# A change to a kernel

A Trainium2 kernel in Tile. Each change is traced through the code before it is run; then its result is given, and at the end why.

## The inputs

From the reference program:

~~~python
kernel_name = 'mk_adaln_ffn_d1_seqx_r8_2f0212'
~~~

The reference program's inputs, by name, type and shape:

~~~text
x: float32 [128, 32, 512]
itok_B_78_3631: int32 [128]
L0_cond_log_dt: float32 [32]
L0_cond_C: float32 [32, 64, 2]
L0_cond_log_A_real: float32 [32, 64]
L0_cond_A_imag: float32 [32, 64]
L0_cond_D: float32 [32]
L0_ffn_gate_w: float32 [1376, 512]
L0_ffn_up_w: float32 [1376, 512]
L0_ffn_down_w: float32 [512, 1376]
L0_ffn_gate_w_scale: float32 []
L0_ffn_up_w_scale: float32 []
L0_ffn_down_w_scale: float32 []
L0_ffn_gate_in_scale: float32 []
L0_ffn_up_in_scale: float32 []
L0_ffn_down_in_scale: float32 []
~~~

## The kernel

This version passes the check below. Parts that the changes do not touch are left out, as marked.

~~~python
import itertools
import math
from contextlib import ExitStack
import concourse.bass as bass
import concourse.tile as tile
from concourse import mybir
from concourse._compat import with_exitstack
F32 = mybir.dt.float32
BF16 = mybir.dt.bfloat16
I32 = mybir.dt.int32
U8 = mybir.dt.uint8
U16 = mybir.dt.uint16
F8 = mybir.dt.float8e4
# ... lines 14 to 17 left out
P = 128
# ... lines 19 to 23 left out
def exp_exact(nc, pool, out, x, shape):
# ... lines 25 to 34 left out
    nc.vector.tensor_scalar(b, k, 127.0, 0.0, ALU.add, ALU.max)
    bits = pool.tile(shape, I32, name="ex_bits")
    nc.vector.tensor_scalar(bits, b, 255.0, 2.0**23, ALU.min, ALU.mult)
    nc.vector.scalar_tensor_tensor(out, p, 1.0, bits.bitcast(F32), ALU.add, ALU.mult)
def less_turns(nc, out, k, x):
    yield nc.vector.tensor_scalar(k, x, 0.5 / math.pi, None, ALU.mult)
    for o, c in ((x, TWO_PI_1), (out, TWO_PI_2)):
        yield nc.vector.scalar_tensor_tensor(o, k, -c, x, ALU.mult, ALU.add)
@with_exitstack
def ssm_fp8_ffn(
    ctx: ExitStack,
    tc: tile.TileContext,
    xT: bass.AP,
    lens: bass.AP,
    ssm: bass.AP,
    gateT: bass.AP,
    upT: bass.AP,
    downT: bass.AP,
    scales: bass.AP,
    xb: list[bass.AP],
    outs: list[bass.AP],
):
    nc = tc.nc
    L, H, B = xT.shape
    N = ssm.shape[0] // 2
    I = gateT.shape[1]
    LC = L // P
    IC = (I + P - 1) // P
    IP = IC * P
    NA, NB = 16, 32
    HG = 4
    T = HG * B
    G = H // HG
    assert 2 * N == P and B == P and NA * NB == L and H % HG == 0
# ... lines 69 to 103 stand in the diff
    FI = I // P
    def load_gate_up(w, src, i0, i1, queue=nc.sync):
        return queue.dma_start(w[:, :, i0:i1], src[:, i0:i1].rearrange("(c p) i -> p c i", p=P))
    def load_down(i0, i1, queue=nc.sync):
        if i0 < FI:
            queue.dma_start(
                dw[:, i0 : min(i1, FI), :],
                downT[i0 * P : min(i1, FI) * P, :].rearrange("(c p) l -> p c l", p=P),
            )
        if i1 > FI:
# ... lines 114 to 127 stand in the diff
    spare = kg.tile([P, 1], F32, name="spare")
    warm = kg.tile([P, 1], F32, name="warm")
    nc.gpsimd.memset(warm, 0.0)
    still = kg.tile([P, 512], BF16, name="still")
    nc.gpsimd.memset(still, 0.0)
    idx_i = kg.tile([P, NK], I32, name="idx_i")
    nc.gpsimd.iota(idx_i[:, 0:NA], pattern=[[-NB, NA]], base=NB * (NA - 1), channel_multiplier=0)
    nc.gpsimd.iota(idx_i[:, NC:], pattern=[[-1, NB]], base=NB - 1, channel_multiplier=0)
    idx = kg.tile([P, NK], F32, name="idx")
    nc.gpsimd.tensor_copy(idx[:, 0:NA], idx_i[:, 0:NA])
    nc.gpsimd.tensor_copy(idx[:, NC:], idx_i[:, NC:])
    nc.gpsimd.memset(idx[:, NA:NC], 0.5)
    sign = kg.tile([P, 1], F32, name="sign")
    nc.gpsimd.memset(sign[0:N], 1.0)
    nc.gpsimd.memset(sign[N:P], -1.0)
    half_pi = kg.tile([P, 1], F32, name="half_pi")
    nc.gpsimd.memset(half_pi, math.pi / 2)
    upper = kg.tile([P, 1], F32, name="upper")
    nc.gpsimd.memset(upper[0:N], math.pi / 2)
    nc.gpsimd.memset(upper[N:P], 0.0)
# ... lines 148 to 154 stand in the diff
    def after(done):
        return tc.issue_after(done.ins)
    exp_there = table(AF.Exp, warm)
    SH = [P, H]
    def small(name, shape=SH):
        return kg.tile(shape, F32, name=name)
    aim, ca, cb = sm[:, 2, :], sm[:, 3, :], sm[:, 4, :]
    den, a2, U, V = small("den"), small("a2"), small("U"), small("V")
    sa, ta, tb = small("sa"), small("ta"), small("tb")
    signs_there = nc.scalar.activation(sa, ca, AF.Copy, scale=sign)
# ... lines 165 to 168 left out
    ex = small("ex", [P, 2, H])
    exp_exact(nc, kg, ex, sm[:, 0:2, :], [P, 2, H])
    dt, are = ex[:, 0, :], ex[:, 1, :]
    wim, wre = small("wim"), small("wre")
    wre_there = nc.vector.scalar_tensor_tensor(wre, are, -1.0, dt, ALU.mult, ALU.mult)
    with after(wre_there):
        nc.vector.tensor_mul(wim, aim, dt)
    def keep_busy(n, there=None):
        nothing = ps.tile([P, 512], F32, name="nothing", tag="gp")
        if there is not None:
            nc.tensor.matmul(nothing[0:NA, 0:NB], idx[:, 0:NA], there, start=True, stop=True)
        for _ in range(n):
            nc.tensor.matmul(nothing, still[:, 0:P], still, start=True, stop=True)
    keep_busy(14)
    keep_busy(12, wim)
    class Powers:
        def __init__(self, n):
            self.n, (self.h0, self.h1) = n, batches[n]
            self.hs = slice(self.h0, self.h1)
            self.H = self.h1 - self.h0
        def tile(self, name, w, shared=True, dtype=F32):
            m = "" if self.n and shared else str(self.n)
            hs = HB if self.n else self.H
            return kg.tile([P, hs, w], dtype, name=name + m, tag=name + m)[:, 0 : self.H, :]
        def angles(self):
            S = [P, self.H, NK]
            ph = self.tile("ph", NK)
            made = nc.vector.tensor_mul(ph, wim[:, self.hs].unsqueeze(2).to_broadcast(S), idx.unsqueeze(1).to_broadcast(S))
            self.ang = self.tile("ang", NC + NK)
            self.cos, self.sin, self.zb = (
                self.ang[:, :, c0:c1] for c0, c1 in ((0, NC), (NC, 2 * NC), (2 * NC, NC + NK))
            )
            yield made
            for done in less_turns(nc, self.ang[:, :, NC:], self.tile("turns", NK, dtype=I32), ph):
                yield done
            for o, r in ((self.cos, self.sin), (self.zb[0:N], self.zb[0:N])):
                yield nc.vector.scalar_tensor_tensor(o, r, -1.0, r, ALU.mult, ALU.min)
# ... lines 206 to 213 left out
        def sines(self, between=lambda: None):
            nc.scalar.activation(self.sin, self.sin, AF.Sin)
            done = nc.scalar.activation(self.cos, self.cos, AF.Sin, bias=half_pi)
            with after(done):
                done = between() or done
            with after(done):
                return nc.scalar.activation(self.zb, self.zb, AF.Sin, bias=upper)
        def coefficients(self):
            sin, cos = self.sin[:, :, NA], self.cos[:, :, NA]
            u, v = U[:, self.hs], V[:, self.hs]
            cm1, sw, e, ere, eim, t1, t2, self.al, self.be = (
                self.tile(name, 1)[:, :, 0] for name in ("cm1", "sw", "e1", "ere", "eim", "t1", "t2", "al", "be")
            )
            yield nc.vector.scalar_tensor_tensor(e, self.mag[:, :, NK - 2], 1.0, th[:, self.hs], ALU.add, ALU.mult)
            yield nc.vector.scalar_tensor_tensor(cm1, sin, -2.0, sin, ALU.mult, ALU.mult)
            yield nc.vector.scalar_tensor_tensor(sw, sin, 2.0, cos, ALU.mult, ALU.mult)
            yield nc.vector.scalar_tensor_tensor(ere, cm1, 1.0, e, ALU.add, ALU.mult)
            yield nc.vector.scalar_tensor_tensor(eim, e, 1.0, sw, ALU.add, ALU.mult)
            yield nc.vector.tensor_add(ere, ere, cm1)
            yield nc.vector.tensor_mul(t1, v, eim)
            yield nc.vector.tensor_mul(t2, u, eim)
            yield nc.vector.tensor_mul(self.al, u, ere)
            yield nc.vector.tensor_mul(self.be, v, ere)
            yield nc.vector.tensor_add(self.al, self.al, t1)
            yield nc.vector.tensor_sub(self.be, self.be, t2)
        def products(self):
            S2, S = [P, self.H, 2, NC], [P, self.H, NA]
            za = self.ang[:, :, 0 : 2 * NC].rearrange("p h (s a) -> p h s a", s=2)
            yield nc.vector.tensor_mul(za, za, self.mag[:, :, 0:NC].unsqueeze(2).to_broadcast(S2))
            yield nc.vector.tensor_mul(self.zb, self.zb, self.mag[:, :, NC:])
# ... lines 244 to 265 stand in the diff
    th = small("th")
    with after(exp_there), after(square_there):
        silu_there = first.magnitudes()
    with after(silu_there):
        first_sines = first.sines(lambda: nc.scalar.activation(th, wre, AF.Tanh, scale=0.5))
    keep_busy(4, th)
    with after(parts_there):
# ... lines 273 to 275 left out
        nc.gpsimd.tensor_mul(tb, cb, are)
        nc.gpsimd.tensor_sub(U, U, ta)
        coeffs_there = nc.gpsimd.tensor_add(V, V, tb)
    with after(turned):
        nc.vector.reciprocal(den, den)
        nc.vector.scalar_tensor_tensor(U, U, 2.0, den, ALU.mult, ALU.mult)
        nc.vector.scalar_tensor_tensor(V, V, 2.0, den, ALU.mult, ALU.mult)
# ... lines 283 to 289 stand in the diff
    same = const.tile([P, 1], F32, name="same")
    with after(first_done):
        nc.vector.reciprocal(inv, sc[:, 3:6])
        nc.vector.scalar_tensor_tensor(nsc, sc[:, 0:3], -1.0, sc[:, 3:6], ALU.mult, ALU.mult)
        nc.vector.tensor_mul(nsc[:, 1:2], nsc[:, 1:2], inv[:, 2:3])
        nc.vector.tensor_scalar(psc, nsc[:, 0:2], -1.0, None, ALU.mult)
        nc.vector.tensor_tensor(same, sc[:, 3:4], sc[:, 4:5], ALU.is_equal)
    ngate, nup, ndown = nsc[:, 0:1], nsc[:, 1:2], nsc[:, 2:3]
    pgate, pup = psc[:, 0:1], psc[:, 1:2]
    lf = const.tile([P, B + 1], F32, name="lf")
    key = kg.tile([P, B + 1], F32, name="key")
    col_i = kg.tile([P, B + 1], I32, name="col_i")
# ... lines 302 to 405 stand in the diff
    fin = chk.tile([P, 2 * G], F32, name="fin")
    big = chk.tile([P, G * NB_Q], F32, name="big")
    low = chk.tile([P, 2 * LC + IC], F32, name="low")
    with after(coeffs_there):
        nc.gpsimd.memset(low, 0.0)
    any_bad = chk.tile([1, 1], I32, name="any_bad")
    ones = chk.tile([P, 1], F32, name="ones")
    with after(coeffs_there):
        nc.gpsimd.memset(ones, 1.0)
    def low_halves(pool):
        n = 0
        for w in (gw, uw, dw):
# ... lines 418 to 428 stand in the diff
        nc.vector.tensor_scalar(ok[:, 0:nf], fin, 3.0e38, None, ALU.is_lt)
        nc.vector.tensor_scalar(ok[:, nf : nf + nb], big, 3.0e38, None, ALU.is_lt)
        nc.vector.tensor_scalar(ok[:, nf + nb : nf + nb + nl], low, 0.0, None, ALU.is_equal)
        nc.vector.tensor_copy(ok[:, nf + nb + nl : nf + nb + nl + 1], same)
        nc.vector.tensor_scalar(ok[:, nf + nb + nl + 1 :], fits[:, 0, :], 0.0, None, ALU.is_gt)
        bad = chk.tile([P, 1], F32, name="bad")
        nc.vector.tensor_reduce(bad, ok, AX.X, ALU.min)
        nc.vector.tensor_scalar(bad, bad, -1.0, 1.0, ALU.mult, ALU.add)
        bp = ps.tile([1, 1], F32, name="bp", tag="cp")
        with after(behind):
            nc.tensor.matmul(bp, ones, bad, start=True, stop=True)
        nc.vector.tensor_scalar(any_bad, bp, 0.0, None, ALU.is_gt)
# ... lines 441 to 483 stand in the diff
                return done
            def quantise(out, v, acc):
                F = v.shape[1]
                m = vp.tile([P, BATCH * T], BF16, name="m", bufs=4)[:, 0:F]
                nc.scalar.activation(m, v, AF.Abs, scale=2.0**20 * (1.0 + 2.0**-6), accum_out=acc)
                yield nc.vector.scalar_tensor_tensor(v, m, 1.5 * 2.0**14, v, ALU.max, ALU.add)
                yield nc.vector.scalar_tensor_tensor(out, m, 1.5 * 2.0**14, v, ALU.max, ALU.subtract)
                yield nc.vector.tensor_scalar(out, out, FP8_MAX, -FP8_MAX, ALU.min, ALU.max)
            STEPS = {1: 1, 2: 2, 3: 1, 5: 1, 6: 1, 7: 1, 9: 1, IC - 1: 1}
            EARLY = firsts[3]
            def gate_up(g, qs, between):
                hq = hp.tile([P, IC, T], BF16, name="hq")
                jobs = []
                todo = itertools.chain.from_iterable(jobs)
                done = multiplied = None
                for b, (i0, i1) in enumerate(zip(firsts, firsts[1:])):
                    F = (i1 - i0) * T
                    v = vp.tile([P, F], F32, name=f"v{i1 - i0}", bufs=2 * (i1 - i0))
                    for i in range(i0, i1):
                        gp = ps.tile([P, T], F32, name="gp")
                        up = ps.tile([P, T], F32, name="up")
                        for o, w in ((gp, gm), (up, um)):
                            o = o.rearrange("p (h n) -> p h n", h=HG)
                            with after(multiplied) if multiplied else ExitStack():
                                for c in range(LC):
                                    multiplied = nc.tensor.matmul(
                                        o[:, :, 0 : CAPS[c]],
                                        w[:, c, i * P : (i + 1) * P],
                                        qs[:, :, OFF[c] : OFF[c] + CAPS[c]],
                                        start=(c == 0),
                                        stop=(c == LC - 1),
                                    )
                        s = vp.tile([P, T], F32, name="s")
# ... lines 517 to 524 left out
                        with after(done):
                            for done in itertools.islice(todo, STEPS.get(i, 0)):
                                pass
                        if i in between:
                            with after(gated), after(done):
                                between[i](hq)
                return hq, multiplied, done, jobs[3:]
            LATE = IC - 2
            class Down:
                def __init__(self, g, hq, xn, units, tags, between=iter(()), some=0):
                    self.g, self.hq, self.xn, self.units, self.tags = g, hq, xn, units, tags
                    self.between, self.some = between, some
                    self.dps = [None] * len(units)
                def multiply(self, n, i0, i1):
                    j, l0, l1 = self.units[n]
                    if not i0:
                        self.dps[n] = ps.tile([P, L], F32, name="dp", tag=self.tags[n])[:, 0 : l1 - l0]
                    for i in range(i0, i1):
                        done = nc.tensor.matmul(
                            self.dps[n],
                            self.hq[:, i, j * B : (j + 1) * B],
                            dm[:, i, l0:l1],
                            start=(i == 0),
                            stop=(i == IC - 1),
                        )
                    return done
                def put_out(self, n):
                    j, l0, l1 = self.units[n]
                    o = self.xn[:, j * L + l0 : j * L + l1]
                    added = nc.vector.scalar_tensor_tensor(o, self.dps[n], ndown, o, ALU.mult, ALU.add)
                    with after(added):
                        list(itertools.islice(self.between, self.some))
                    if self.g == G - 1:
                        nc.gpsimd.indirect_dma_start(outs[self.g + n], at, o, None)
                    elif n == len(self.units) - 1:
# ... lines 560 to 664 stand in the diff
                with after(last):
                    last = d.multiply(2, 0, LATE)
                for n in range(HG):
                    if (g, n) == (G - 2, HG - 1):
                        break
                    with after(last):
                        last = d.multiply(n, LATE if n < 3 else 0, IC)
                    with after(done):
                        done = d.put_out(n)
                if g == 0:
                    with after(sent):
# ... lines 676 to 681 stand in the diff
                with after(done):
                    *_, done = job
            with after(done):
                done = before.put_out(HG - 1)
            for i0, i1 in ((0, EARLY), (EARLY, LATE)):
                for n in range(3):
                    with after(last):
                        last = d.multiply(n, i0, i1)
            for n in range(len(halves)):
                with after(last):
                    last = d.multiply(n, LATE if n < 3 else 0, IC)
                    if n == len(halves) - 2:
                        with after(done):
                            verdict(last)
                d.put_out(n)
    def wide():
        with ExitStack() as arm:
            wp = arm.enter_context(tc.tile_pool(name="wp", bufs=1))
            wp2 = arm.enter_context(tc.tile_pool(name="wp2", bufs=2))
            masks = [wp.tile([P, LC, B], F32, name=f"mask{n}") for n in range(2)]
            for n, m in enumerate(masks):
                build_mask(m, inv[:, n : n + 1])
            def quantise(out, v, F):
                nc.vector.tensor_scalar(v, v, FP8_MAX, -FP8_MAX, ALU.min, ALU.max)
                m = wp2.tile([P, 4 * T], F32, name="wm")
                nc.scalar.activation(m[:, 0:F], v, AF.Copy, scale=2.0**20)
                mi = m.bitcast(I32)[:, 0:F]
                nc.vector.tensor_scalar(mi, mi, 0x7F800000, 0x00400000, ALU.bitwise_and, ALU.bitwise_or)
# ... lines 710 to 725 stand in the diff
                    y = q.rearrange("p c t -> p (c t)")
                    quantise(y, y, LC * T)
                hq = wp.tile([P, IC, T], F32, name="whq")
                for i in range(IC):
                    gp = ps.tile([P, T], F32, name="gp")
                    up = ps.tile([P, T], F32, name="up")
                    for o, w, q in ((gp, gw, qs[0]), (up, uw, qs[1])):
                        for c in range(LC):
                            nc.tensor.matmul(
# ... lines 735 to 738 left out
                                stop=(c == LC - 1),
                            )
                    s = wp2.tile([P, T], F32, name="ws", bufs=1)
                    v = wp2.tile([P, T], F32, name="wv", bufs=1)
                    nc.scalar.activation(s, gp, AF.Silu, scale=ngate)
                    nc.vector.scalar_tensor_tensor(v, up, nup, s, ALU.mult, ALU.mult)
                    quantise(hq[:, i, :], v, T)
                for j in range(HG):
                    dp = ps.tile([P, L], F32, name="dp")
                    for i in range(IC):
                        nc.tensor.matmul(
                            dp,
                            hq[:, i, j * B : (j + 1) * B],
                            dw[:, i, :],
                            start=(i == 0),
                            stop=(i == IC - 1),
                        )
                    o = xn[:, j * L : (j + 1) * L]
                    nc.vector.scalar_tensor_tensor(o, dp, ndown, o, ALU.mult, ALU.add)
# ... lines 758 to 765 left out
def kernel(**inputs):
# ... lines 767 to 790 left out
    B, H, L = a["x"].shape
# ... lines 792 to 800 left out
    xb = [args.pop(f"x{g}") for g in range(len(groups))]
# ... lines 802 to 807 left out
~~~

## The check

Each version is built for the chip and then run in the instruction-level simulator with its race detector on. The run must end, and the outputs must be finite and agree with the reference within bounds. A version can fail by a data race, a semaphore race, a deadlock, NaN or inf, wrong values, a read of memory that it has not written, or a refusal by the build. The simulator fills memory that was never written with NaN and refuses most reads of bytes that still belong to an earlier tile. Tile gives a tile its slot at its first write; tiles of one tag take their slots in the order in which the code first writes them, while other ready work may be reordered; a deadlock over slots is found when the kernel is built.

## Change 1, to the kernel above

~~~diff
--- before.py
+++ after.py
@@ -69,35 +69,20 @@
     CAPS = [B, 124, 84, 40]
     OFF = [sum(CAPS[:c]) for c in range(LC)]
     NQ = sum(CAPS)
-    CHUNKS = [3, 1, 2, 0]
     const = ctx.enter_context(tc.tile_pool(name="const", bufs=1))
     xp = ctx.enter_context(tc.tile_pool(name="xp", bufs=3))
     dram = ctx.enter_context(tc.tile_pool(name="dram", bufs=1, space=bass.MemoryType.DRAM))
     sm = const.tile([P, 6, H], F32, name="sm")
     nc.sync.dma_start(sm, ssm)
-    def chunk_of(g, c):
-        return xT[c * P : (c + 1) * P, g * HG : (g + 1) * HG, :].rearrange("p h b -> p (h b)")
-    def add_chunks(xg):
-        xs = xp.tile([P, T], F32, name="xs", bufs=1)
-        nc.vector.tensor_add(xs, xg[:, 0, :], xg[:, 1, :])
-        return xs
-    def load_sums(g):
-        xs = xp.tile([P, T], F32, name="xs", bufs=1)
-        nc.gpsimd.dma_start(xs, chunk_of(g, 1))
-        return xs, nc.gpsimd.dma_start(xs, chunk_of(g, 0), accum_op=ALU.add)
-    def load_x(g, queue=nc.sync):
-        xg = xp.tile([P, LC, T], F32, name="xg", bufs=1)
-        queue.dma_start(
-            xg.rearrange("p c (h b) -> p c h b", b=B),
-            xT[:, g * HG : (g + 1) * HG, :].rearrange("(c p) h b -> p c h b", p=P),
-        )
-        return xg
+    len_i = const.tile([P, B + 1], I32, name="len_i")
+    nc.scalar.dma_start(len_i[:, 0:B], lens.to_broadcast([P, B]))
+    nc.scalar.dma_start(len_i[:, B:], bass.AP(lens.tensor, lens.offset, [[1, P], [1, 1]]))
     sc = const.tile([P, 6], F32, name="sc")
-    nc.sync.dma_start(sc, scales.to_broadcast([P, 6]))
-    len_i = const.tile([P, B + 1], I32, name="len_i")
-    nc.sync.dma_start(len_i[:, 0:B], lens.to_broadcast([P, B]))
-    nc.sync.dma_start(len_i[:, B:], bass.AP(lens.tensor, lens.offset, [[1, P], [1, 1]]))
-    x0 = load_x(0)
+    nc.scalar.dma_start(sc, scales.to_broadcast([P, 6]))
+    def rows_of_x():
+        return xp.tile([P, HG * L], F32, name="xn")
+    x0 = rows_of_x()
+    nc.sync.dma_start(x0, xb[0])
     gw = const.tile([P, LC, IP], F32, name="gw")
     uw = const.tile([P, LC, IP], F32, name="uw")
     dw = const.tile([P, IC, L], F32, name="dw")
@@ -114,14 +99,14 @@
             queue.dma_start(dw[0 : I - FI * P, FI, :], downT[FI * P :, :])
     I1, I2, IH = 2 * P, 3 * P, 6 * P
     load_gate_up(gw, gateT, 0, I2)
+    load_gate_up(uw, upT, 0, I1)
     ps = ctx.enter_context(tc.tile_pool(name="ps", bufs=2, space=PSUM))
     kg = ctx.enter_context(tc.tile_pool(name="kg", bufs=1))
     HB = 512 // NB
     batches = [(0, HG), (HG, HB), (HB, H)]
     NC = NA + 1
     NK = NC + NB
-    RB, RZ = 2 * P // NB, P // NB
-    NR = 2 * RB + NA
+    NR, RZ = NA, P // NB
     KP = (NR + RZ) * NB
     kpads = [dram.tile([h1 - h0, KP], F32, name=f"kpad{n}") for n, (h0, h1) in enumerate(batches)]
     kts = [kg.tile([NR + RZ, h1 - h0, NB], F32, name=f"kt{n}") for n, (h0, h1) in enumerate(batches)]
@@ -148,7 +133,7 @@
     last = kg.tile([1, NR], F32, name="last")
     nc.gpsimd.memset(last, 0.0)
     nc.gpsimd.memset(last[:, NR - 1 :], 1.0)
-    gas = [kg.tile([P, w, NR + RZ], F32, name=f"ga{n}") for n, w in enumerate((HG, HB))]
+    gas = [kg.tile([P, w, NR], F32, name=f"ga{n}") for n, w in enumerate((HG, HB))]
     nc.gpsimd.memset(kts[0], 0.0)
     def table(func, ready):
         return nc.scalar.activation(spare, ready, func)
@@ -244,22 +229,17 @@
             cos, sin = self.cos[:, :, 0:NA], self.sin[:, :, 0:NA]
             yield nc.vector.tensor_mul(cos, cos, self.al.unsqueeze(2).to_broadcast(S))
             yield nc.vector.tensor_mul(sin, sin, self.be.unsqueeze(2).to_broadcast(S))
-            ga = self.ga = gas[min(self.n, 1)][:, 0 : self.H, :]
-            k0 = NR - NA
-            yield nc.vector.tensor_add(ga[:, :, k0:NR], sin, cos)
-            def pair(c0, step):
-                a = ga[:, :, c0 : c0 + RB]
-                return bass.AP(a.tensor, a.offset, [*a.ap[:-1], [step, 2], a.ap[-1]])
-            yield nc.vector.tensor_sub(pair(0, RB), pair(k0, RB), pair(k0 + RZ, 0))
-        def response(self, behind=None):
+            self.ga = gas[min(self.n, 1)][:, 0 : self.H, :]
+            yield nc.vector.tensor_add(self.ga, sin, cos)
+        def response(self, behind=None, queue=nc.sync):
             kp = ps.tile([NR, self.H, NB], F32, name="kp", tag="dp")
             for j in range(self.H):
-                nc.tensor.matmul(kp[:, j, :], self.ga[:, j, 0:NR], self.zb[:, j, :], start=j == 0, stop=False)
+                nc.tensor.matmul(kp[:, j, :], self.ga[:, j, :], self.zb[:, j, :], start=j == 0, stop=False)
             done = nc.tensor.matmul(kp[:, :, NB - 1], last, sm[0:1, 5, self.hs], start=False, stop=True)
             kt = kts[self.n]
             with after(behind) if behind else ExitStack():
                 copied = nc.vector.tensor_copy(kt[0:NR], kp)
-            written = nc.sync.dma_start(kpads[self.n].rearrange("h (a b) -> a h b", b=NB), kt)
+            written = queue.dma_start(kpads[self.n].rearrange("h (a b) -> a h b", b=NB), kt)
             return done, copied, written
     first = Powers(0)
     *_, turned = first.angles()
@@ -283,7 +263,7 @@
     *_, first_done = *first.coefficients(), *first.products()
     done, copied, _ = first.response()
     with after(done):
-        keep_busy(22)
+        keep_busy(7)
     inv = const.tile([P, 3], F32, name="inv")
     nsc = const.tile([P, 3], F32, name="nsc")
     psc = const.tile([P, 2], F32, name="psc")
@@ -302,104 +282,75 @@
     col_f = kg.tile([P, B + 1], F32, name="col_f")
     row_i = const.tile([P, LC], I32, name="row_i")
     row_f = const.tile([P, LC], F32, name="row_f")
-    l_i = kg.tile([P, L], I32, name="l_i")
-    mask = const.tile([P, L], U8, name="mask")
+    mask = const.tile([P, NQ], U8, name="mask")
     limits = kg.tile([P, 2, LC - 1], F32, name="limits")
     fits = const.tile([P, 2, LC - 1], F32, name="fits")
     own = lf[:, B:]
-    shared = [const.tile([P, 2, P], F32, name=f"shared{n}") for n in range(HG)]
-    many = kg.tile([P, 1], F32, name="many")
-    with after(first_done):
-        nc.vector.memset(many, float(B))
+    lengths = kg.tile([P, P], F32, name="lengths")
+    number = kg.tile([P, 1], F32, name="number")
+    eye = const.tile([P, P], F32, name="eye")
     with after(coeffs_there):
         nc.gpsimd.tensor_scalar(lf, len_i, 0.0, float(L), ALU.max, ALU.min)
         nc.gpsimd.iota(col_i[:, 0:B], pattern=[[-1, B]], base=B - 1, channel_multiplier=0)
         nc.gpsimd.iota(col_i[:, B:], pattern=[[0, 1]], base=B - 1, channel_multiplier=-1)
         nc.gpsimd.tensor_copy(col_f, col_i)
-        for t in shared:
-            nc.gpsimd.memset(t[:, 1, :], 0.0)
-        gpsimd_there = nc.gpsimd.tensor_scalar(key, lf, many, None, ALU.mult)
-    with after(gpsimd_there):
-        nc.gpsimd.tensor_add(key, key, col_f)
-        for s, c in enumerate(CHUNKS):
-            nc.gpsimd.iota(l_i[:, s * P : (s + 1) * P], pattern=[[-1, P]], base=(c + 1) * P - 1, channel_multiplier=0)
-        mask_there = nc.gpsimd.tensor_scalar(mask, l_i, own, 255.0, ALU.is_lt, ALU.mult)
+        nc.gpsimd.iota(row_i, pattern=[[P, LC]], base=P - 1, channel_multiplier=-1)
+        nc.gpsimd.tensor_copy(row_f, row_i)
+        nc.gpsimd.tensor_scalar(number, col_f[:, B:], -1.0, B - 1.0, ALU.mult, ALU.add)
+        lengths_there = nc.gpsimd.tensor_copy(lengths, own.to_broadcast([P, P]))
     def build_mask(m, value, chunks=range(LC)):
         for c in chunks:
             done = nc.gpsimd.tensor_scalar(m[:, c, :], lf[:, 0:B], row_f[:, c : c + 1], value, ALU.is_gt, ALU.mult)
         return done
     rank = kg.tile([P, 1], F32, name="rank")
-    perm = const.tile([P, B], BF16, name="perm")
-    number = kg.tile([P, 1], BF16, name="number")
+    perm = const.tile([P, B], F32, name="perm")
     counted = kg.tile([P, B], F32, name="counted")
     index = const.tile([P, 1], I32, name="index")
     with after(copied):
-        xs0 = add_chunks(x0)
+        nc.vector.scalar_tensor_tensor(key, lf, float(B), col_f, ALU.mult, ALU.add)
         nc.vector.tensor_scalar(counted, key[:, 0:B], key[:, B:], 0.0, ALU.is_gt, ALU.add, accum_out=rank)
         nc.vector.tensor_scalar(rank, rank, -1.0, B - 1.0, ALU.mult, ALU.add)
         sorted_there = nc.vector.tensor_scalar(perm, col_f[:, 0:B], rank, None, ALU.is_equal)
-    with after(mask_there):
+    sorted_lengths = ps.tile([P, B], F32, name="sl", tag="cp")
+    nc.tensor.matmul(sorted_lengths, lengths, perm, start=True, stop=True)
+    order = ps.tile([P, 1], F32, name="op", tag="dp")
+    nc.tensor.matmul(order, perm, number, start=True, stop=True)
+    with after(sorted_there):
+        for c in range(LC):
+            nc.vector.tensor_scalar(
+                mask[:, OFF[c] : OFF[c] + CAPS[c]],
+                sorted_lengths[:, 0 : CAPS[c]],
+                row_f[:, c : c + 1],
+                255.0,
+                ALU.is_gt,
+                ALU.mult,
+            )
+        mask_there = nc.vector.tensor_copy(index, order)
+    with after(lengths_there):
         if IP > I:
             nc.gpsimd.memset(gw[:, :, I:], 0.0)
             nc.gpsimd.memset(uw[:, :, I:], 0.0)
             nc.gpsimd.memset(dw[I - FI * P :, FI, :], 0.0)
         for kt in kts[1:]:
             nc.gpsimd.memset(kt, 0.0)
-        nc.gpsimd.tensor_scalar(number, col_f[:, B:], -1.0, B - 1.0, ALU.mult, ALU.add)
-        nc.gpsimd.iota(row_i, pattern=[[P, LC]], base=P - 1, channel_multiplier=-1)
-        nc.gpsimd.tensor_copy(row_f, row_i)
+        nc.gpsimd.tensor_scalar(eye, col_f[:, 0:B], col_f[:, B:], None, ALU.is_equal)
         for c in range(1, LC):
             nc.gpsimd.memset(limits[:, 0, c - 1 : c], float(c * P))
             nc.gpsimd.memset(limits[:, 1, c - 1 : c], float(B - 1 - CAPS[c]))
         nc.gpsimd.tensor_scalar(fits[:, 0, :], limits[:, 0, :], own, None, ALU.is_ge)
         nc.gpsimd.tensor_scalar(fits[:, 1, :], limits[:, 1, :], rank, None, ALU.is_lt)
         nc.gpsimd.tensor_add(fits[:, 0, :], fits[:, 0, :], fits[:, 1, :])
-    def indices(behind):
-        op = ps.tile([P, 1], F32, name="op", tag="dp")
-        with after(behind):
-            nc.tensor.matmul(op, perm, number, start=True, stop=True)
-        yield
-        nc.vector.tensor_copy(index, op)
     at = bass.IndirectOffsetOnAxis(ap=index, axis=0)
     def load_sorted(g):
-        xn = xp.tile([P, HG * L], F32, name="xn", bufs=2)
+        xn = rows_of_x()
         nc.gpsimd.indirect_dma_start(xn, None, xb[g], at)
         return xn
     chk = ctx.enter_context(tc.tile_pool(name="chk", bufs=1))
     def toeplitz(pool, h):
         n = next(n for n, (_, h1) in enumerate(batches) if h < h1)
-        st = pool.tile([P, 5, P], F32, name="st")
-        kpad, at = kpads[n], kpads[n].offset + (h - batches[n][0]) * KP
-        done = nc.sync.dma_start(st[:, 1:4, :], bass.AP(kpad.tensor, at + 5 * P, [[1, P], [1, 3 * P]]))
-        done = nc.sync.dma_start(st[:, 0:5:4, :], bass.AP(kpad.tensor, at, [[1, P], [2 * P, 2], [1, P]]))
-        return st, done
-    def convolve(st, xg, xs, j, scale, before):
-        b = slice(j * B, (j + 1) * B)
-        sp = ps.tile([P, P], F32, name="sp", tag="gp")
-        nc.tensor.matmul(sp, xs[:, b], st[:, 1, :], start=True, stop=True)
-        t = shared[j]
-        with after(before) if before else ExitStack():
-            copied = nc.scalar.activation(t[:, 0, :], sp, AF.Copy, scale=scale)
-        cp = ps.tile([P, LC, P], F32, name="cp")
-        nc.tensor.matmul(cp[:, 1:4:2, :], xg[:, 0, b], st[:, 2:4, :], start=True, stop=False)
-        nc.tensor.matmul(cp[:, 0:4:2, :], xg[:, 2, b], st[:, 2:4, :], start=False, stop=False)
-        nc.tensor.matmul(cp[:, 1:3, :], xg[:, 1, b], st[:, 3:5, :], start=False, stop=False)
-        nc.tensor.matmul(cp[:, 0, :], xg[:, 3, b], st[:, 3, :], start=False, stop=False)
-        done = nc.tensor.matmul(cp[:, 0, :], xg[:, 0, b], st[:, 0, :], start=False, stop=True)
-        return cp, t.unsqueeze(1).to_broadcast([P, 2, 2, P]), done, copied
-    def convolve_wide(st, xg, xs, j, pool):
-        b = slice(j * B, (j + 1) * B)
-        k3, K2, K1, K0, k2 = (st[:, n, :] for n in range(5))
-        sp = ps.tile([P, B], F32, name="sp", tag="gp")
-        nc.tensor.matmul(sp, K2, xs[:, b], start=True, stop=True)
-        t = pool.tile([P, B], F32, name="wt", bufs=1)
-        nc.scalar.activation(t, sp, AF.Copy)
-        cp = ps.tile([P, LC, B], F32, name="cp")
-        nc.tensor.matmul(cp, K0, xg[:, :, b], start=True, stop=False)
-        nc.tensor.matmul(cp[:, 1:4:2, :], K1, xg[:, 0:3:2, b], start=False, stop=False)
-        nc.tensor.matmul(cp[:, 2, :], k2, xg[:, 1, b], start=False, stop=False)
-        nc.tensor.matmul(cp[:, 3, :], k3, xg[:, 0, b], start=False, stop=True)
-        return cp, t
+        st = pool.tile([P, LC, P], F32, name="st")
+        kpad = kpads[n]
+        return st, nc.sync.dma_start(st, bass.AP(kpad.tensor, kpad.offset + (h - batches[n][0]) * KP, [[1, P], [1, LC * P]]))
     BATCH = 2
     firsts = [0, *range(1, IC - 2, BATCH), IC - 2, IC - 1, IC]
     NB_Q = len(firsts) - 1
@@ -418,11 +369,11 @@
             F = w.shape[2]
             for c in range(w.shape[1]):
                 junk = pool.tile([P, T], F32, name="s")
-                nc.scalar.activation(
+                done = nc.scalar.activation(
                     junk.bitcast(U8)[:, 0:F], w.bitcast(U16)[:, c, 0 : 2 * F : 2], AF.Copy, accum_out=low[:, n : n + 1]
                 )
                 n += 1
-                yield
+                yield done
     def verdict(behind):
         nf, nb, nl = fin.shape[1], big.shape[1], low.shape[1]
         ok = chk.tile([P, nf + nb + nl + LC], F32, name="ok")
@@ -441,43 +392,51 @@
     def narrow():
         with ExitStack() as arm:
             stp = arm.enter_context(tc.tile_pool(name="stp", bufs=4))
-            yp = arm.enter_context(tc.tile_pool(name="yp", bufs=2))
+            yp = arm.enter_context(tc.tile_pool(name="yp", bufs=3))
+            xtp = arm.enter_context(tc.tile_pool(name="xtp", bufs=4))
             hp = arm.enter_context(tc.tile_pool(name="hp", bufs=2))
             vp = arm.enter_context(tc.tile_pool(name="vp", bufs=3))
             gm, um, dm = (w.bitcast(BF16)[:, :, 1::2] for w in (gw, uw, dw))
-            def conv(g, q, j, xg, xs, before):
+            def by_length(g, j, xn):
+                xp_ = ps.tile([P, NQ], F32, name="xp", tag=("gp", "up")[j % 2])
+                for c in range(LC):
+                    o, n = xp_[:, OFF[c] : OFF[c] + CAPS[c]], CAPS[c]
+                    x = xn[:, j * L + c * P : j * L + (c + 1) * P]
+                    if g:
+                        done = nc.tensor.transpose(o, x[0:n], eye[0:n, 0:n])
+                    else:
+                        done = nc.tensor.matmul(o, x, perm[:, 0:n], start=True, stop=True)
+                return xp_, done
+            def take(xp_, before):
+                xt = xtp.tile([P, NQ], F32, name="xt")
+                with after(before) if before else ExitStack():
+                    return xt, nc.scalar.activation(xt, xp_, AF.Copy)
+            def conv(g, j, xt):
                 st, loaded = toeplitz(stp, g * HG + j)
-                cp, t, convolved, copied = convolve(st, xg, xs, j, inv[:, 0:1], before)
-                nc.vector.scalar_tensor_tensor(
-                    q[:, j, :].rearrange("p (k c l) -> p k c l", k=2, c=2),
-                    cp.rearrange("p (k c) l -> p k c l", k=2),
-                    inv[:, 0:1],
-                    t,
-                    ALU.mult,
-                    ALU.add,
-                    saturate=False,
-                )
-                words = q.bitcast(I32)[:, j, :]
-                made = nc.vector.tensor_tensor(words, words, mask.bitcast(I32), ALU.bitwise_and)
-                return convolved, made, loaded, copied
-            def sort(q, qs, j, before):
-                pq = ps.tile([P, NQ], F32, name="pq", tag="up")
-                for c in range(LC):
-                    done = nc.tensor.matmul(
-                        pq[:, OFF[c] : OFF[c] + CAPS[c]],
-                        q[:, j, CHUNKS.index(c) * P : (CHUNKS.index(c) + 1) * P],
-                        perm[:, 0 : CAPS[c]],
-                        start=True,
-                        stop=True,
-                    )
-                with after(before):
-                    return done, nc.scalar.activation(qs[:, j, :], pq, AF.Copy, saturate=False)
+                cp = ps.tile([P, NQ], F32, name="cp")
+                nc.tensor.matmul(cp, st[:, LC - 1, :], xt, start=True, stop=False)
+                for d in range(1, LC):
+                    for c in range(d, LC):
+                        done = nc.tensor.matmul(
+                            cp[:, OFF[c] : OFF[c] + CAPS[c]],
+                            st[:, LC - 1 - d, :],
+                            xt[:, OFF[c - d] : OFF[c - d] + CAPS[c]],
+                            start=False,
+                            stop=c == LC - 1 and d == LC - 1,
+                        )
+                return cp, done, loaded
+            def quantise_y(qs, j, cp, before, done):
+                with after(before) if before else ExitStack():
+                    made = nc.scalar.activation(qs[:, j, :], cp, AF.Copy, scale=inv[:, 0:1], saturate=False)
+                words = qs.bitcast(I32)[:, j, :]
+                with after(done) if done else ExitStack():
+                    return made, nc.vector.tensor_tensor(words, words, mask.bitcast(I32), ALU.bitwise_and)
             def check_q(g, q):
                 for n in range(2):
                     junk = vp.tile([P, T], F32, name="s")
                     done = nc.scalar.activation(
-                        junk.bitcast(BF16),
-                        q[:, n * HG // 2 : (n + 1) * HG // 2, :].rearrange("p h l -> p (h l)"),
+                        junk.bitcast(BF16)[:, 0 : HG // 2 * NQ],
+                        q[:, n * HG // 2 : (n + 1) * HG // 2, :].rearrange("p h n -> p (h n)"),
                         AF.Abs,
                         accum_out=fin[:, 2 * g + n : 2 * g + n + 1],
                     )
@@ -560,105 +519,90 @@
                         nc.gpsimd.indirect_dma_start(outs[self.g], at, self.xn, None)
                     return added
             others = [Powers(n) for n in range(1, len(batches))]
-            with after(copied):
-                list(others[0].angles())
+            with after(mask_there):
+                *_, turned = others[0].angles()
             with after(first_sines):
                 silu_there = others[0].magnitudes()
-            with after(silu_there):
-                sines_there = others[0].sines()
-            list(others[0].coefficients())
-            xg, xs = x0, xs0
-            q = yp.tile([P, HG, L], F8, name="q")
+            xps, sent, xts = [by_length(0, j, x0)[0] for j in range(HG)], silu_there, []
+            for xp_ in xps:
+                xt, sent = take(xp_, sent)
+                xts.append(xt)
+            with after(sent):
+                sent = others[0].sines()
+            *_, made = *others[0].coefficients(), *others[0].products()
             qs = yp.tile([P, HG, NQ], F8, name="qs")
+            done = made
             for j in range(HG):
-                convolved, made, loaded, sines_there = conv(0, q, j, xg, xs, sines_there)
-                if j == 0:
-                    with after(made):
-                        list(others[0].products())
-                else:
-                    with after(convolved):
-                        done, sines_there = sort(q, qs, j - 1, sines_there)
+                cp, convolved, loaded = conv(0, j, xts[j])
+                sent, done = quantise_y(qs, j, cp, sent, done if j > 1 else None)
             with after(loaded):
-                load_gate_up(uw, upT, 0, I1)
                 load_gate_up(gw, gateT, I2, IH)
                 load_gate_up(uw, upT, I1, IH)
                 load_gate_up(gw, gateT, IH, I)
                 load_gate_up(uw, upT, IH, I)
-            with after(done):
-                *_, written = others[0].response(made)
-            to_index = indices(done)
-            next(to_index)
-            with after(done):
-                sort(q, qs, HG - 1, sines_there)
-            lows, q_first = low_halves(vp), q
-            loads = []
-            turn = kg.tile([P, 1], BF16, name="turn")
-            def sums_1(hq):
-                with after(nc.gpsimd.tensor_copy(turn, hq[:, 0, 0:1])):
-                    loads.append(load_sums(1))
-            def sorted_0(hq):
-                list(to_index)
-                loads.append(load_sorted(0))
-            first_loads = {
-                2: lambda hq: loads.append(load_x(1, nc.scalar)),
-                3: sums_1,
-                5: lambda hq: loads.append(load_down(0, EARLY, nc.scalar)),
-                7: lambda hq: loads.append(load_down(EARLY, IC, nc.scalar)),
-                9: sorted_0,
-            }
+            with after(convolved):
+                others[0].response(done, nc.gpsimd)
+            lows = low_halves(vp)
+            turn = kg.tile([P, 2], BF16, name="turn")
+            xns = {}
+            def rows(g, i):
+                def load(hq):
+                    with after(nc.gpsimd.tensor_copy(turn[:, g : g + 1], hq[:, i, 0:1])):
+                        xns[g] = load_sorted(g)
+                return load
+            first_loads = {3: rows(1, 0), 7: rows(0, firsts[1])}
             whole = [(j, 0, L) for j in range(HG)]
             halves = [*whole[:-1], (HG - 1, 0, L // 2), (HG - 1, L // 2, L)]
             for g in range(G):
                 hq, multiplied, done, jobs = gate_up(g, qs, first_loads if g == 0 else {})
-                if g == 0:
-                    x_next, (xs_next, _), _, _, xn_next = loads
-                xn = xn_next
+                xn = xns.pop(g)
                 if g == 2:
                     others[1].response()
                 if g == G - 1:
                     break
                 some = {0: (others[1].angles(), 2), 1: (itertools.chain(others[1].coefficients(), others[1].products()), 5)}
                 d = Down(g, hq, xn, whole, ["dp", "dp", "cp", "cp"], *some.get(g, ()))
-                xg, xs = x_next, xs_next
-                q = yp.tile([P, HG, L], F8, name="q")
-                qs = yp.tile([P, HG, NQ], F8, name="qs")
+                before, qs = qs, yp.tile([P, HG, NQ], F8, name="qs")
                 last, sent = multiplied, None
+                xps, xts = [], []
+                def turn_head(j):
+                    with after(last):
+                        return by_length(g + 1, j, xns[g + 1])
+                for j in range(2):
+                    xp_, last = turn_head(j)
+                    xt, sent = take(xp_, sent)
+                    xts.append(xt)
+                for n in range(2):
+                    with after(last):
+                        last = d.multiply(n, 0, EARLY)
                 for j in range(HG):
+                    with after(last):
+                        cp, last, loaded = conv(g + 1, j, xts[j])
+                    if j < 2:
+                        xp_, last = turn_head(j + 2)
+                        xt, sent = take(xp_, sent)
+                        xts.append(xt)
                     if j in (0, 2):
                         with after(done):
                             *_, done = jobs.pop(0)
-                    with after(last), after(done):
-                        last, done, loaded, sent = conv(g + 1, q, j, xg, xs, sent)
-                    if j == 1:
-                        for n in range(2):
-                            with after(last):
-                                last = d.multiply(n, 0, EARLY)
-                    if j >= 2:
-                        with after(last):
-                            last, sent = sort(q, qs, j - 2, sent)
-                with after(loaded):
-                    if g + 2 < G:
-                        x_next = load_x(g + 2)
+                    sent, done = quantise_y(qs, j, cp, sent, done)
+                if g == 0:
+                    with after(loaded):
+                        load_down(0, EARLY)
+                        load_down(EARLY, IC)
                 if g + 2 < G:
-                    xs_next, summed = load_sums(g + 2)
-                with after(summed):
-                    xn_next = load_sorted(g + 1)
+                    xns[g + 2] = load_sorted(g + 2)
                 with after(sent):
                     if g == 0:
                         sent = others[1].magnitudes()
                     else:
-                        list(itertools.islice(lows, 4))
+                        for sent in itertools.islice(lows, 4):
+                            pass
+                with after(sent):
+                    check_q(g, before)
                 for n in range(2):
                     with after(last):
                         last = d.multiply(n, EARLY, LATE)
-                for n in range(2, HG):
-                    with after(last):
-                        last, sent = sort(q, qs, n, sent)
-                with after(sent):
-                    if g == 0:
-                        sent = check_q(0, q_first)
-                with after(sent):
-                    check_q(g + 1, q)
                 for job in jobs:
                     with after(done):
                         *_, done = job
@@ -676,6 +620,7 @@
                         others[1].sines()
             with after(multiplied):
                 last = d.multiply(HG - 1, 0, IC)
+            check_q(G - 1, qs)
             before = d
             d = Down(g, hq, xn, halves, ["dp", "gp", "up", "gp", "up"])
             for job in jobs:
@@ -710,16 +655,26 @@
                 nc.vector.scalar_tensor_tensor(v, m[:, 0:F], 1.5 * 2.0**14, v, ALU.max, ALU.add)
                 nc.vector.scalar_tensor_tensor(out, m[:, 0:F], 1.5 * 2.0**14, v, ALU.max, ALU.subtract)
             for g in range(G):
-                xg = load_x(g)
-                xs = add_chunks(xg)
-                xn = xp.tile([P, HG * L], F32, name="xn", bufs=2)
+                xg = wp.tile([P, LC, T], F32, name="xg")
+                nc.sync.dma_start(
+                    xg.rearrange("p c (h b) -> p c h b", b=B),
+                    xT[:, g * HG : (g + 1) * HG, :].rearrange("(c p) h b -> p c h b", p=P),
+                )
+                xn = rows_of_x()
                 nc.sync.dma_start(xn, xb[g])
                 qs = [wp.tile([P, LC, T], F32, name=f"wq{n}") for n in range(2)]
                 for j in range(HG):
-                    cp, t = convolve_wide(toeplitz(wp, g * HG + j)[0], xg, xs, j, wp2)
+                    st, cp = toeplitz(wp, g * HG + j)[0], ps.tile([P, LC, B], F32, name="cp")
+                    for c in range(LC):
+                        nc.tensor.matmul(
+                            cp[:, c:, :],
+                            st[:, LC - 1 - c, :],
+                            xg[:, 0 : LC - c, j * B : (j + 1) * B],
+                            start=c == 0,
+                            stop=c == LC - 1,
+                        )
                     y, y1 = (q[:, :, j * B : (j + 1) * B] for q in qs)
-                    nc.vector.tensor_copy(y[:, 0:2, :], cp[:, 0:2, :])
-                    nc.vector.tensor_add(y[:, 2:4, :], cp[:, 2:4, :], t.unsqueeze(1).to_broadcast([P, 2, B]))
+                    nc.vector.tensor_copy(y, cp)
                     nc.vector.tensor_mul(y1, y, masks[1])
                     nc.vector.tensor_mul(y, y, masks[0])
                 for q in qs:
~~~

### Trace

1. The hunks in order, with what each touches.
   - Hunk 1: `xg`, `xs` and their loaders go; `x0` becomes a `[P, HG*L]` row tile of tag `xn` in pool `xp` (3 slots). The length and scale loads move to the scalar queue.
   - Hunk 2: adds an early `load_gate_up(uw, upT, 0, I1)`; `NR` becomes `NA`.
   - Hunks 3 and 4: `gas` shrinks to `[P, w, NR]`; `response` gains `queue`.
   - Hunk 5: `keep_busy(22)` becomes 7.
   - Hunk 6: `mask` becomes `[P, NQ]`; `lengths`, `eye`, fp32 `perm` and `number` appear; PSUM tiles `sl` (tag cp) and `op` (tag dp); a new `toeplitz`.
   - Hunk 7: `low_halves` yields its instruction.
   - Hunk 8: `by_length`, `take`, `conv`, `quantise_y`; pool `xtp`.
   - Hunk 9: the group loop is rewritten. `first_loads` keeps only keys 3 and 7, and `load_down` moves.
   - Hunk 10: `check_q(G - 1, qs)` is added after `last = d.multiply(HG - 1, 0, IC)`.
   - Hunk 11: the wide arm gets its own `xg` and a four-step convolution.

2. Does the shorter padded kernel still hold what `toeplitz` reads? NA=16, NB=32, so `NR`=16, `RZ`=4 and `KP`=640, with L=512. `idx` counts down, so position i holds k[511-i] and positions 512..639 are zero. `st[p, n, m]` reads p+128n+m, at most 127+384+127=638, inside 640. Plane 3-d at (p, m) gives k[128d+127-m-p]. That is the lag from input (c-d)*128+p to output c*128+127-m. The zero rows come from `nc.gpsimd.memset(kts[0], 0.0)` and `nc.gpsimd.memset(kt, 0.0)`. `last` puts its 1.0 at row 15, and column NB-1 is lag 0. The layout closes.

3. Is the sorted order right? `key` = len*128+127-b, and `counted` counts the greater keys. `rank` becomes 127-count, and `perm[p, b]` is 1 where b equals count, so the longest come first. `number` = -(127-p)+127 = p, so `order` gives the source row of each place. `lengths.T @ perm` gives the sorted lengths on every partition. `row_f` = 128c+127-p matches the reversed output row, so `mask` keeps l < length. Each name is written earlier in the code: `row_f` and `lengths` on GpSimd, `perm` on VectorE. This closes.

4. PSUM legality of `by_length` and `conv`. NQ=128+124+84+40=376 fp32, or 1504 bytes, one bank. In `by_length` each chunk clears the bank's bits with its own start. The Trainium skill's PSUM page says that clears bits and not data; nothing accumulates there, so finished columns survive. In `conv` one start covers all 376 columns. Later matmuls add into `OFF[c]`, reading `OFF[c-d]` for `CAPS[c]` columns, and `CAPS` falls with c, so the slice stays inside chunk c-d. For c=3, d=3 it is 40 columns of chunk 0. This closes.

5. Do words and shapes match in `quantise_y` and `check_q`? 376 fp8 bytes are 94 words, and `mask` U8 is also 94 words. `check_q` covers 2*376=752 elements, inside the 1024 BF16 elements of `junk`. The loop checks groups 0..G-2 through `before`, and the added call checks G-1, so `fin` is covered.

6. Can the `xn` slots deadlock? First writes run: `x0`, sorted 1 (at i=3), sorted 0 (at i=7). That fills three slots. Sorted 2 needs `x0` released; its last readers are the four `by_length(0, j, x0)` calls, which come earlier. In iteration g, sorted g+2 needs group g-1 gone, and its output DMA was issued in iteration g-1. The last load is at g=G-3. No cycle.

7. PSUM tags: the four initial `xps` take gp, up, gp, up, two slots each, and `take` drains them. Each Down in the group loop puts heads 0 and 1 on dp, and `conv` uses cp until heads 2 and 3. Four tags of two banks fill eight banks. No cycle shows.

8. Who writes `dw` before the Down multiply reads it? The old writers were the `first_loads` entries `5: lambda hq: loads.append(load_down(0, EARLY, nc.scalar))` and `7: lambda hq: loads.append(load_down(EARLY, IC, nc.scalar))`. Both ran inside `gate_up(0, ...)`, so before the first Down. Both are deleted. The new calls stand in the loop:
   `if g == 0:` / `with after(loaded):` / `load_down(0, EARLY)` / `load_down(EARLY, IC)`.

9. Trip g=0 by hand. `gate_up` runs with keys 3 and 7, which load only sorted rows. `d = Down(...)` follows. Two heads are turned by `turn_head`. Then comes `for n in range(2):` with `last = d.multiply(n, 0, EARLY)`. `multiply` issues a matmul with moving operand `dm[:, i, l0:l1]` for i from 0 to EARLY-1, and `dm` is `dw.bitcast(BF16)[:, :, 1::2]`. Only after this does the four-head `conv` loop run, and only after that does `load_down` appear.

10. Might the dependency tracking still place the load first? Dependencies follow the traced code order. The matmul is traced before the DMA, so the pair is a write after a read: the load waits for the matmul. The load is also inside `after(loaded)`, where `loaded` is head 3's `toeplitz` DMA, which the code places after these multiplies. Nothing moves the load ahead.

11. Is there another writer of `dw[:, 0:EARLY, :]`? The only other printed write is `nc.gpsimd.memset(dw[I - FI * P :, FI, :], 0.0)`, made when IP > I. It touches chunk FI=IC-1 alone, in the padding partitions. `EARLY = firsts[3]`, which is 5 with BATCH=2 for an IC long enough to give two full batches, so chunks 0 to 4 are not covered. The left-out parts are untouched by the change, and the version before loaded `dw` at keys 5 and 7, so nothing printed suggests another load.

12. Effect: heads 0 and 1 of group 0 multiply `hq` by `dw` chunks that hold nothing written. The simulator fills those bytes with NaN, and the product would go through `put_out` into `xn` and `outs[0]`. The verdict looks at `fin`, `big`, `low`, `same` and `fits`, none of which sees these products, so nothing routes around it. From g=1 on, the weights are loaded.

13. Remaining places: `turn[:, g:g+1]` has two columns for g in 0 and 1, and reads `hq` chunks 0 and 1, made before i=3 and i=7. In the wide arm `cp[:, c:, :]` takes `xg[:, 0:LC-c]` with plane 3-c, the same lag as in step 2. SBUF in the narrow arm falls on balance: `xg`, `xs`, `shared`, `l_i` and `q` go, against `xtp` and the third `xn`.

14. Weighing: steps 2 to 7 and 13 close. Steps 8 to 12 give a fault on every schedule: the group-0 Down matmuls read down weights whose load is traced later. The cause is a read of memory never written; NaN in the output would be its later consequence. The forecast is failure by that read.

Verdict before the run: it reads memory that it has not written, or goes out of bounds (chance of passing: 4 in 100).

### Result

The version read memory that it had not written, or went out of bounds.

~~~text
RuntimeError: Attempt to read data for sbuf tensor dw_74 (id: 12) accessed memory that's uninitialized
~~~

## Trying a fix

Steps 8 to 11 found this fault: `dw_74` is the tile `dw`, whose chunks 0 to `EARLY`-1 are read by `d.multiply(n, 0, EARLY)` at g=0 before `load_down(0, EARLY)` is traced. A repair must place that load ahead of the multiplies; the second load already precedes its readers.

~~~diff
--- before.py
+++ after.py
@@ -541,4 +541,5 @@
                 load_gate_up(gw, gateT, IH, I)
                 load_gate_up(uw, upT, IH, I)
+                load_down(0, EARLY)
             with after(convolved):
                 others[0].response(done, nc.gpsimd)
@@ -589,5 +590,4 @@
                 if g == 0:
                     with after(loaded):
-                        load_down(0, EARLY)
                         load_down(EARLY, IC)
                 if g + 2 < G:
~~~

The load of chunks 0 to `EARLY`-1 now precedes every Down multiply, so Tile makes the matmuls wait for it. The load of `EARLY` to `IC` still precedes `multiply(n, EARLY, LATE)` and the checks of `dw` in `low_halves`. No tile or slot is added. The main risk is a second fault in the new sorting and convolution, hidden by the early stop; steps 2 to 7 found none, and the build had already passed. Chance of passing: 84 in 100.

The patched version passed the check.

The run confirms that `load_down(0, EARLY)` must be traced ahead of the g=0 multiplies; it does not test other placements, and the patched version was not run on a chip. The patch cures the fault: those matmuls now depend on their load. It gives up the place of that load behind group 1's `toeplitz` loads. Another place is in trip g=0, just before `d = Down(...)`. The later load kept its place and the whole passed.

## Why change 1 failed

The deciding rule is that a read needs its write earlier in the traced order. Tile draws dependencies from the order in which the code writes the accesses, so a load traced later can only wait for the reader; it cannot feed it. The code and the message support this. Before the change, the `first_loads` callbacks 5 and 7 ran inside `gate_up(0, ...)` and kept both loads ahead of any Down.

A chip would multiply whatever `dw` held, so the outputs of group 0's heads 0 and 1 would most likely be wrong (not run).

The trace in hindsight. The deciding steps 8 to 10 hold. Step 11 excluded the padding memset as a writer and rested partly on left-out parts; the message bears it out. Step 12's NaN is the later consequence and was not reached. The build went through for this version, so the SBUF space that step 13 weighs is enough for it. The patched version keeps the new layout, mask, sorting and slot use of steps 2 to 7, and its pass bears them out for the inputs and the arm that the check runs.

To carry over. When a change moves a load to a later place in the code, find the first read, in code order, of the bytes that it writes and check that the load is traced before that read: Tile turns a late load into a write after the read, not a wait.
